# A change to a kernel

A Trainium2 kernel in Tile. Each change is traced through the code before it is run; then its result is given, and at the end why.

## The inputs

From the reference program:

~~~python
kernel_name = 'mk_gnn_ffn_d4_gnn_r16_cf23c2'
~~~

The reference program's inputs, by name, type and shape:

~~~text
x: float32 [625, 512]
src: int32 [10000]
dst: int32 [10000]
edge_weight: float32 [10000]
L0_gnn_W: float32 [512, 512]
L0_gnn_b: float32 [512]
L0_ffn_ln1_g: float32 [512]
L0_ffn_ln1_b: float32 [512]
L0_ffn_Wq: float32 [512, 512]
L0_ffn_bq: float32 [512]
L0_ffn_Wk: float32 [512, 512]
L0_ffn_bk: float32 [512]
L0_ffn_Wv: float32 [512, 512]
L0_ffn_bv: float32 [512]
L0_ffn_Wo: float32 [512, 512]
L0_ffn_bo: float32 [512]
L0_ffn_gate_W: float32 [512, 8]
L0_ffn_gate_b: float32 [8]
L0_ffn_W1: float32 [8, 512, 2048]
L0_ffn_b1: float32 [8, 2048]
L0_ffn_W2: float32 [8, 2048, 512]
L0_ffn_b2: float32 [8, 512]
L1_gnn_W: float32 [512, 512]
L1_gnn_b: float32 [512]
L1_ffn_ln_g: float32 [512]
L1_ffn_ln_b: float32 [512]
L1_ffn_wg_group: float32 [512, 4]
L1_ffn_wg_inner: float32 [4, 512, 8]
L1_ffn_W1: float32 [4, 8, 512, 128]
L1_ffn_b1: float32 [4, 8, 128]
L1_ffn_W2: float32 [4, 8, 128, 512]
L1_ffn_b2: float32 [4, 8, 512]
L1_ffn_gln_g: float32 [4, 512]
L1_ffn_gln_b: float32 [4, 512]
L2_gnn_gate_W: float32 [512, 4]
L2_gnn_gate_b: float32 [4]
L2_gnn_Wl: float32 [4, 2, 512, 512]
L2_gnn_bl: float32 [4, 2, 512]
L2_gnn_Wr: float32 [4, 2, 512, 512]
L2_ffn_W_ih: float32 [4, 2048, 512]
L2_ffn_W_hh: float32 [4, 2048, 512]
L2_ffn_b_ih: float32 [4, 2048]
L2_ffn_b_hh: float32 [4, 2048]
L2_ffn_W_sel: float32 [4, 1536]
L2_ffn_b_sel: float32 [4]
L3_gnn_W1: float32 [512, 1024]
L3_gnn_b1: float32 [1024]
L3_gnn_W2: float32 [1024, 512]
L3_gnn_b2: float32 [512]
L3_ffn_pos_w: float32 [512, 1, 3]
L3_ffn_pos_b: float32 [512]
L3_ffn_qkv_w: float32 [1536, 512]
L3_ffn_qkv_b: float32 [1536]
L3_ffn_wo_w: float32 [512, 512]
L3_ffn_wo_b: float32 [512]
~~~

## The kernel

This version passes the check below. Parts that the changes do not touch are left out, as marked.

~~~python
from contextlib import ExitStack
import concourse.bass as bass
import concourse.tile as tile
from concourse import mybir
from concourse.bass import ds
from concourse._compat import with_exitstack
F32 = mybir.dt.float32
F16 = mybir.dt.float16
BF16 = mybir.dt.bfloat16
I32 = mybir.dt.int32
U32 = mybir.dt.uint32
AF = mybir.ActivationFunctionType
ALU = mybir.AluOpType
AX = mybir.AxisListType
ET = mybir.EngineType
PSUM = bass.MemoryType.PSUM
DRAM = bass.MemoryType.DRAM
N, D, P, NT = 625, 512, 125, 5
KC = D // 128
HALVES = ((0, 313), (313, 312))
EDGES = 10000
EC = EDGES // P
EPS = 1e-5
NEG = -3.0e38
FAR = -1.0e30
HEADS = 8
STEPS = 25
BLOCKS = N // STEPS
# ... lines 29 to 34 stand in the diff
        nc = tc.nc
        pool = lambda name, bufs, **k: stack.enter_context(tc.tile_pool(name=name, bufs=bufs, **k))
        self.keep = pool("keep", 1)
        self.dram = pool("scratch", 1, space=DRAM)
        self.stack = stack
        self.open_mid("right")
        part = self.keep.tile([128, 1], F32, name="part")
        nc.gpsimd.iota(part, pattern=[[0, 1]], base=0, channel_multiplier=1,
                       allow_small_or_imprecise_dtypes=True)
        self.ident = self.keep.tile([128, 128], F32, name="ident")
        nc.vector.tensor_scalar(self.ident, self.iota[:, :128], part, None, op0=ALU.is_equal)
        self.ones = self.keep.tile([128, 128], F32, name="ones")
        nc.vector.memset(self.ones, 1.0)
        nc.sync.dma_start(self.x, ins["x"].rearrange("(t p) d -> p t d", p=P))
        self.graph = {
            k: self.dram.tile([P, NT, N], F32, name=f"graph_{k}") for k in ("weighted", "mean", "sym")
        }
    def open_mid(self, side):
        self.outer, self.inner = (self.stack.enter_context(ExitStack()) for _ in range(2))
        pool = lambda of, name, bufs: of.enter_context(self.tc.tile_pool(name=name + side, bufs=bufs, side=side))
        self.weights = pool(self.outer, "weights", 3)
        self.small = pool(self.outer, "small", 2)
        mid = pool(self.inner, "mid", 1)
        self.iota = mid.tile([128, N], F32, name="iota")
# ... lines 59 to 68 stand in the diff
        self.nc.scalar.dma_start(t, bass.AP(tensor=src.tensor, offset=src.offset, ap=[[0, 128], [1, n]]))
        return t
    def columns(self, pool, ps, src, n, name):
        rows = self.small.tile([128, 128], F32, name="rows")
        self.nc.scalar.dma_start(rows[:n], src)
        return self.flip(pool, ps, rows, n, name)
    def flip(self, pool, ps, rows, n, name):
        pt = ps.tile([128, 512], F32, name="pt")
        self.nc.tensor.transpose(pt[:, :n], rows[:n], self.ident[:n, :n])
        t = pool.tile([128, n], F32, name=name)
        self.nc.vector.tensor_copy(t, pt[:, :n])
        return t
    def rsqrt(self, out, v, shape):
# ... lines 82 to 87 left out
        nc.vector.tensor_scalar(s, s, -0.5, 1.5, op0=ALU.mult, op1=ALU.add)
        nc.vector.tensor_mul(out, out, s)
    def layernorm(self, dst, src, g=None, b=None, st=None):
        nc = self.nc
        mv = self.small.tile([P, NT, 2], F32, name="ln_mv")
        if st is None:
            st = self.small.tile([P, NT, 6], F32, name="ln_st")
            for t in range(NT):
                nc.vector.bn_stats(st[:, t], src[:, t])
        for t in range(NT):
            nc.vector.bn_aggr(mv[:, t], st[:, t])
# ... lines 99 to 102 left out
        for t in range(NT):
            if g is None:
                nc.vector.tensor_scalar(dst[:, t], src[:, t], mv[:, t, 0:1], r[:, t:t + 1],
                                        op0=ALU.subtract, op1=ALU.mult)
            else:
                nc.vector.scalar_tensor_tensor(dst[:, t], src[:, t], mv[:, t, 0:1], g[:P], op0=ALU.subtract, op1=ALU.mult)
                nc.vector.scalar_tensor_tensor(dst[:, t], dst[:, t], r[:, t:t + 1], b[:P], op0=ALU.mult, op1=ALU.add)
    def feature_major(self, ps, dst, src):
        nc = self.nc
        for t in range(NT):
            pt = ps.tile([128, 512], F32, name="pt")
            for k in range(KC):
                nc.tensor.transpose(pt[:, k * P:(k + 1) * P], src[:, t, k * 128:(k + 1) * 128],
                                    self.ident[:P, :P])
            self.copy(t, dst[:, :, t * P:(t + 1) * P], pt[:, :KC * P].rearrange("p (k n) -> p k n", k=KC))
    def copy(self, turn, dst, src):
        if turn % 2:
            self.nc.scalar.copy(dst, src)
        else:
            self.nc.vector.tensor_copy(dst, src)
    def top8(self, values, n, pool):
        nc = self.nc
        mx = pool.tile([P, n, 8], F32, name="top_v")
        at = pool.tile([P, n, 8], U32, name="top_i")
        for i in range(n):
            nc.vector.max(mx[:, i], values[:, i])
            nc.vector.max_index(at[:, i], mx[:, i], values[:, i])
        atf = pool.tile([P, n, 8], F32, name="top_f")
        nc.vector.tensor_copy(atf, at)
        return mx, atf
    def one_hot(self, out, atf, i, weight, n):
# ... lines 134 to 136 left out
        nc.vector.tensor_tensor(out, out, weight.to_broadcast([P, n, 8]), ALU.mult)
# ... lines 138 to 145 left out
    def aggregate_T(self, ps, dst, m, h):
        for f in range(KC):
            for i, (n0, w) in enumerate(HALVES):
                pa = ps.tile([128, 512], F32, name="pa")
                for s in range(NT):
                    self.nc.tensor.matmul(pa[:, :w], h[:, s, f * 128:(f + 1) * 128], m[:, s, n0:n0 + w],
                                          start=s == 0, stop=s == NT - 1)
                self.copy(i, dst[:, f, n0:n0 + w], pa[:, :w])
# ... lines 154 to 163 left out
    def attention(self, qT, kT, v, wo, scale, topk, finish):
# ... lines 165 to 167 left out
        with ExitStack() as st:
            E = st.enter_context
            work = E(tc.tile_pool(name="att", bufs=2))
# ... lines 171 to 182 left out
            def softmax(i):
# ... lines 184 to 192 left out
                if topk:
                    rest = work.tile([P, 2, N], F32, name="rest")
                    for x in range(2):
                        nc.vector.match_replace(rest[:, x], m8[:, x], sc[x], NEG)
# ... lines 197 to 199 left out
                yield
                if topk:
                    n8 = stat.tile([P, 2, 8], F32, name="n8")
                    for x in range(2):
                        nc.vector.max(n8[:, x], rest[:, x])
                    for x in range(2):
                        nc.vector.match_replace(rest[:, x], n8[:, x], rest[:, x], NEG)
                    for x in range(2):
                        nc.vector.scalar_tensor_tensor(p[:, x], rest[:, x], NEG, p[:, x], op0=ALU.is_equal,
                                                       op1=ALU.mult, accum_out=tot[:, x:x + 1])
                nc.vector.reciprocal(rt, tot)
                for x in range(2):
                    if topk or x:
                        nc.scalar.activation(p[:, x], p[:, x], AF.Copy, scale=rt[:, x:x + 1])
                    else:
                        nc.vector.tensor_scalar(p[:, x], p[:, x], rt[:, x:x + 1], None, op0=ALU.mult)
                state[i] = p
                yield
            def transposes(i, x):
# ... lines 219 to 221 left out
                pt = ps.tile([P, 512], F32, name="ptr")
                for k in range(NT):
                    nc.tensor.transpose(pt[:, k * P:(k + 1) * P] if k < 4 else rest_o[:P, x * 128:x * 128 + P],
                                        p[:, x, k * P:(k + 1) * P], self.ident[:P, :P])
                nc.scalar.copy(pT[:, x, :4], pt[:, :4 * P].rearrange("p (k n) -> p k n", k=4))
                if x:
                    dst, src = pT[:, :, 4], rest_o[:P, :256].rearrange("p (x n) -> p x n", x=2)[:, :, :P]
                    if topk:
                        nc.scalar.copy(dst, src)
                    else:
                        nc.vector.tensor_copy(dst, src)
            def pv(i):
                t, c = turns[i]
                _, pT = state.pop(i)
# ... lines 236 to 249 left out
            def project():
                t, oT = state.pop("done")
                out = [scores[half][:P, 768:1024] for half in range(2)]
                for half in range(2):
                    for k in range(PAIRS):
                        nc.tensor.matmul(out[half], oT[:, k], wo[:, k, half * 256:(half + 1) * 256],
# ... lines 256 to 259 left out
            for i in range(n + 3):
                late = state.pop("late", None)
                step = softmax(i) if i < n else iter((0, 0))
                next(step)
# ... lines 264 to 271 left out
                next(step)
# ... lines 273 to 276 left out
def graph_and_L0_gnn(C):
    nc, tc, I = C.nc, C.tc, C.ins
    W0, W1 = 512, N - 512
    with ExitStack() as st:
        E = st.enter_context
        pool = E(tc.tile_pool(name="g", bufs=1))
        hot = E(tc.tile_pool(name="g_hot", bufs=4))
        pse = E(tc.tile_pool(name="g_ps", bufs=1, space=PSUM))
        ps = E(tc.tile_pool(name="g_ps2", bufs=1, space=PSUM))
        src = pool.tile([P, 2, EC], I32, name="edge_i")
        nc.sync.dma_start(src[:, 0], I["src"].rearrange("(p c) -> p c", p=P))
        nc.sync.dma_start(src[:, 1], I["dst"].rearrange("(p c) -> p c", p=P))
# ... lines 289 to 291 left out
        nc.vector.tensor_copy(ef, src)
        iota = pool.tile([P, N], F16, name="iota16")
        nc.vector.tensor_copy(iota, C.iota[:P])
        part = pool.tile([P, 3, EC], F32, name="part")
        short = pool.tile([P, EC], BF16, name="short")
        for k in range(3):
            nc.vector.tensor_copy(short, ew)
            nc.vector.tensor_copy(part[:, k], short)
            if k < 2:
                nc.vector.tensor_sub(ew, ew, part[:, k])
        count = pool.tile([P, NT, N], F32, name="count")
        weighted = pool.tile([P, NT, N], F32, name="weighted")
        def edge_pass(dst, columns, between):
            wide = [pse.tile([P, W0], F32, name=f"wide{t}") for t in range(NT)]
            rest = [pse.tile([P, 4, 128], F32, name=f"rest{i}") for i in range(2)]
            for c in range(EC):
# ... lines 308 to 310 left out
                for t in range(NT):
                    for k, hd in enumerate(moving):
                        first, last = c == 0 and k == 0, c == EC - 1 and k == len(moving) - 1
                        nc.tensor.matmul(wide[t], hs[:, t * P:(t + 1) * P], hd[:, :W0], start=first, stop=last)
                        nc.tensor.matmul(rest[t // 4][:, t % 4, :W1], hs[:, t * P:(t + 1) * P], hd[:, W0:],
                                         start=first and t % 4 == 0, stop=last, skip_group_check=True)
                if between and c % 5 in (1, 3):
                    between.pop(0)()
            for t in range(NT):
                C.copy(t, dst[:, t, :W0], wide[t])
                C.copy(t + 1, dst[:, t, W0:], rest[t // 4][:, t % 4, :W1])
        def hot_dst(c, k=None):
            hd = hot.tile([P, N], BF16, name="hot_dst", tag=f"hot_dst{k}")
            if k is None:
                nc.vector.tensor_scalar(hd, iota, ef[:, 1, c:c + 1], None, op0=ALU.is_equal)
            else:
                nc.vector.tensor_scalar(hd, iota, ef[:, 1, c:c + 1], part[:, k, c:c + 1],
                                        op0=ALU.is_equal, op1=ALU.mult)
            return hd
        edge_pass(count, lambda c: [hot_dst(c)], [])
        T = lambda shape, name: pool.tile(shape, F32, name=name)
# ... lines 332 to 334 left out
        xn, h = T([P, NT, D], "xn"), T([P, NT, D], "h")
        xT = T([128, KC, N], "xT")
        w = C.weight(I["L0_gnn_WT"].rearrange("(k p) n -> p k n", p=128), KC)
# ... lines 338 to 344 left out
        def targets(n0, w_):
            pr = ps.tile([128, 512], F32, name="pt")
            for s in range(NT):
                nc.tensor.matmul(pr[:P, :w_], C.ones[:P, :P], count[:, s, n0:n0 + w_],
                                 start=s == 0, stop=s == NT - 1)
            nc.vector.tensor_copy(drow[:, n0:n0 + w_], pr[:P, :w_])
# ... lines 351 to 357 left out
        def symmetric(m, t, sq, col, row):
            nc.vector.scalar_tensor_tensor(m[:, t], count[:, t], col[:, t:t + 1], row, op0=ALU.mult, op1=ALU.mult)
            diag = m[:, t, t * P:(t + 1) * P]
            nc.vector.scalar_tensor_tensor(diag, C.ident[:P, :P], sq[:, t:t + 1], diag, op0=ALU.mult, op1=ALU.add)
        ssq, tsq = T([P, NT], "ssq"), T([P, NT], "tsq")
        def source_row(t):
# ... lines 364 to 366 left out
            nc.vector.tensor_scalar(dg, C.ident[:P, :P], scol[:, t:t + 1], None, op0=ALU.mult)
            pr = ps.tile([128, 512], F32, name="pt")
            nc.tensor.matmul(pr[:P, :P], C.ones[:P, :P], dg, start=True, stop=True)
            nc.vector.tensor_copy(srow[:, t * P:(t + 1) * P], pr[:P, :P])
# ... lines 371 to 383 left out
        def turn(t):
            pt = ps.tile([128, 512], F32, name="pt")
            for k in range(KC):
                nc.tensor.transpose(pt[:, k * P:(k + 1) * P], xn[:, t, k * 128:(k + 1) * 128], C.ident[:P, :P])
            nc.scalar.copy(xT[:, :, t * P:(t + 1) * P], pt[:, :KC * P].rearrange("p (k n) -> p k n", k=KC))
        def hidden(t):
            ph = ps.tile([128, 512], F32, name="pt")
# ... lines 391 to 393 left out
            po = ps.tile([128, 512], F32, name="pt")
# ... lines 395 to 415 left out
def L0_ffn(C):
    nc, tc, I = C.nc, C.tc, C.ins
    E8, FF = 8, 2048
    W = lambda name: I["L0_ffn_" + name]
    with ExitStack() as st:
        E = st.enter_context
        pool = E(tc.tile_pool(name="a", bufs=1))
        xn = pool.tile([P, NT, D], F32, name="xn")
        ring = E(tc.tile_pool(name="a_w", bufs=RING))
        parts = [(e, q, n) for e in range(E8) for q in range(4) for n in ("W1", "W2")]
        loaded = {}
        def load(upto):
            for key in parts[len(loaded):upto]:
                e, q, n = key
                src = W(n)[e, :, q * 512:(q + 1) * 512] if n == "W1" else W(n)[e, q * 512:(q + 1) * 512, :]
# ... lines 431 to 436 left out
        with ExitStack() as st2:
# ... lines 438 to 441 left out
            with tc.tile_pool(name="a_ps", bufs=2, space=PSUM) as ps:
# ... lines 443 to 466 left out
            def finish(t, out):
                for half in range(2):
                    part = xn[:, t, half * 256:(half + 1) * 256]
# ... lines 470 to 474 left out
        sel = pool.tile([P, NT, E8], F32, name="sel")
        late = pool.tile([P, NT], F32, name="late")
        most = pool.tile([1, 1], I32, name="most")
        with ExitStack() as st2:
# ... lines 479 to 494 left out
            with tc.tile_pool(name="a_ps3", bufs=2, space=PSUM) as ps:
# ... lines 496 to 502 left out
                pr = pool.tile([P, NT, E8], F32, name="probs")
                nc.vector.tensor_tensor(pr, pg, gb[:P, None, :].to_broadcast([P, NT, E8]), ALU.add)
                mx = pool.tile([P, NT], F32, name="gmax")
# ... lines 506 to 527 left out
                top = pool.tile([1, 1], F32, name="top")
# ... lines 529 to 535 left out
                for h in range(E8 * SLOTS // 512):
                    for k in range(KC):
                        pt = ps.tile([128, 512], F32, name="pt")
# ... lines 539 to 542 left out
                for t in range(NT):
                    dg = C.small.tile([P, P], F32, name="junk")
                    nc.vector.tensor_scalar(dg, C.ident[:P, :P], slot[:, t:t + 1], None, op0=ALU.mult)
                    pt = ps.tile([128, 512], F32, name="pt")
# ... lines 547 to 549 left out
            work = E2(tc.tile_pool(name="a_work", bufs=2))
# ... lines 551 to 555 left out
            def first(e, q):
                load(parts.index((e, q, "W1")) + 1 + RING)
                w1 = loaded[e, q, "W1"]
# ... lines 559 to 568 left out
            def second(e, q):
                load(parts.index((e, q, "W2")) + 1 + RING)
                hid, w2 = state[e, q], loaded[e, q, "W2"]
                if q == 0:
                    state[e] = ps_y.tile([128, D], F32, name="y")
                for c in range(4):
                    nc.tensor.matmul(state[e][:SLOTS], hid[:, c], w2[:, c, :], start=q == 0 and c == 0,
# ... lines 576 to 588 left out
            for i, (e, q) in enumerate(steps):
# ... lines 590 to 596 left out
            for t in range(NT):
                nc.vector.scalar_tensor_tensor(C.x[:, t], acc[t], gv[:, t:t + 1], C.x[:, t], op0=ALU.mult, op1=ALU.add)
        count = nc.values_load(most, min_val=0, max_val=N, skip_runtime_bounds_check_because="a number of nodes")
        with tc.If(count > SLOTS):
            L0_late(C, pool, tT, sel)
def L0_late(C, pool, tT, sel):
    nc, tc = C.nc, C.tc
    E8 = 8
    W = lambda name: C.ins["L0_ffn_" + name]
    with ExitStack() as st:
        E = st.enter_context
        pool = E(tc.tile_pool(name="al", bufs=1))
        out = pool.tile([P, NT, D], F32, name="out")
        with tc.tile_pool(name="al_ps", bufs=2, space=PSUM) as ps:
# ... lines 611 to 613 left out
            for t in range(NT):
                pt = ps.tile([128, 512], F32, name="pt")
                nc.tensor.transpose(pt[:E8, :P], sel[:, t], C.ident[:P, :P])
                nc.vector.tensor_copy(selT[:, t], pt[:E8, :P])
# ... lines 618 to 624 left out
        for e in range(E8):
            acc = [ps_o.tile([P, D], F32, name=f"eo{t}") for t in range(NT)]
            for q in range(4):
                w1 = C.weight(W("W1")[e, :, q * 512:(q + 1) * 512].rearrange("(k p) n -> p k n", p=128), KC)
                w2 = C.weight(W("W2")[e, q * 512:(q + 1) * 512, :].rearrange("(k p) n -> p k n", p=128), KC)
                for c in range(4):
                    f = q * 4 + c
                    hid = hid_pool.tile([128, N], F32, name="hid")
                    for n0, n in HALVES:
                        ph = ps_h.tile([128, 512], F32, name="ph")
                        C.linear_T(ph[:, :n], tT, n0, n, w1, c)
                        nc.scalar.activation(hid[:, n0:n0 + n], ph[:, :n], AF.Gelu_apprx_tanh,
                                             bias=b1[:, e * 16 + f:e * 16 + f + 1])
                    for t in range(NT):
                        nc.tensor.matmul(acc[t], hid[:, t * P:(t + 1) * P], w2[:, c, :],
                                         start=f == 0, stop=f == 15)
            for t in range(NT):
                nc.vector.scalar_tensor_tensor(out[:, t], acc[t], sel[:, t, e:e + 1], out[:, t],
                                               op0=ALU.mult, op1=ALU.add)
        for t in range(NT):
            nc.vector.tensor_add(C.x[:, t], C.x[:, t], out[:, t])
def L1_gnn(C):
    nc, tc, I = C.nc, C.tc, C.ins
    with ExitStack() as st:
        E = st.enter_context
# ... lines 650 to 652 left out
        xn = pool.tile([P, NT, D], F32, name="xn")
        C.layernorm(xn, C.x)
        xT = pool.tile([128, KC, N], F32, name="xT")
        C.feature_major(ps, xT, xn)
        w = C.weight(I["L1_gnn_W"].rearrange("(k p) n -> p k n", p=128), KC)
# ... lines 658 to 663 left out
        for t in range(NT):
# ... lines 665 to 668 left out
            nc.vector.scalar_tensor_tensor(y, y, 0.0, xn[:, t], op0=ALU.max, op1=ALU.add)
            nc.gpsimd.tensor_add(C.x[:, t], C.x[:, t], y)
def L1_ffn(C):
    nc, tc, I = C.nc, C.tc, C.ins
    G, EX, NG = 4, 8, 5
    W = lambda name: I["L1_ffn_" + name]
    with ExitStack() as st:
        E = st.enter_context
# ... lines 677 to 682 left out
        lg = pool.tile([P, NT, NG, EX], F32, name="lg")
        nc.vector.memset(lg, FAR)
        with tc.tile_pool(name="c_ps", bufs=2, space=PSUM) as ps:
# ... lines 686 to 693 left out
            for t in range(NT):
                pg = ps.tile([P, G], F32, name="pg")
                C.linear(pg, xT, t, wg)
                nc.vector.tensor_copy(lg[:, t, G, :G], pg)
                pi = ps.tile([P, G * EX], F32, name="pi")
                C.linear(pi, zT, t, wi.rearrange("p k g e -> p k (g e)"))
                nc.vector.tensor_copy(lg[:, t, :G].rearrange("p g e -> p (g e)"), pi)
            b1 = C.columns(pool, ps, W("b1").rearrange("g e h -> (g e) h"), G * EX, "b1")
        n = NT * NG
        tv, tf = C.top8(lg.rearrange("p t g e -> p (t g) e"), n, pool)
# ... lines 704 to 727 left out
        gates = C.dram.tile([128, N], F32, name="gates")
        with tc.tile_pool(name="c_ps1", bufs=2, space=PSUM) as ps:
            for t in range(NT):
                pt = ps.tile([128, 512], F32, name="pt")
                nc.tensor.transpose(pt[:, :P], wide[:, t].rearrange("p g e -> p (g e)"), C.ident[:P, :P])
                C.copy(t, gT[:, t * P:(t + 1) * P], pt[:, :P])
            nc.sync.dma_start(gates, gT)
# ... lines 735 to 745 left out
        def first(g, ex):
            if ex % 4 == 0:
                w1 = C.weights.tile([128, 4, KC, 128], F32, name="w")
                for e in range(4):
                    nc.sync.dma_start(w1[:, e], W("W1")[g, ex + e].rearrange("(k p) h -> p k h", p=128))
                w2 = C.weight(W("W2")[g, ex:ex + 4].rearrange("e h d -> h e d"), 4)
                state["w"] = w1, w2
            w1, w2 = state["w"]
            iw = iw_pool.tile([128, N], F32, name="iw")
            src = gates[32 * g + ex:32 * g + ex + 1, :]
            nc.sync.dma_start(iw, bass.AP(tensor=src.tensor, offset=src.offset, ap=[[0, 128], [1, N]]))
            hid = hid_pool.tile([128, N], F32, name="hid")
            for n0, w in HALVES:
                ph = ps_h.tile([128, 512], F32, name="ph")
                C.linear_T(ph[:, :w], zT, n0, w, w1[:, ex % 4], 0)
# ... lines 761 to 763 left out
            state[g, ex] = hid, w2[:, ex % 4]
        def second(g, ex):
            hid, w2 = state[g, ex]
# ... lines 767 to 771 left out
            for t in range(NT):
                nc.tensor.matmul(state[g][t], hid[:, t * P:(t + 1) * P], w2, start=False, stop=ex == EX - 1)
            if ex == EX - 1:
                norm(g)
        def norm(g):
# ... lines 777 to 790 left out
            for t in range(NT):
                nc.vector.scalar_tensor_tensor(moe[:, t], moe[:, t], mv[:, t, 0:1], gg[:P], op0=ALU.subtract, op1=ALU.mult)
                nc.vector.scalar_tensor_tensor(C.x[:, t], moe[:, t], r[:, t:t + 1], C.x[:, t], op0=ALU.mult, op1=ALU.add)
        steps = [(g, ex) for g in range(G) for ex in range(EX)]
        for i, step in enumerate(steps):
# ... lines 796 to 799 left out
def L2_gnn(C):
    nc, tc, I = C.nc, C.tc, C.ins
    EX = 4
    W = lambda name: I["L2_gnn_" + name]
    with ExitStack() as st:
        E = st.enter_context
        pool = E(tc.tile_pool(name="d", bufs=1))
        m = C.load_graph(pool, "mean")
        xn = pool.tile([P, NT, D], F32, name="xn")
        C.layernorm(xn, C.x)
        xT = pool.tile([128, KC, N], F32, name="xT")
        aT = pool.tile([128, KC, N], F32, name="aT")
        with tc.tile_pool(name="d_ps", bufs=2, space=PSUM) as ps:
            C.feature_major(ps, xT, xn)
# ... lines 814 to 819 left out
            pr = pool.tile([P, NT, 8], F32, name="probs")
            nc.vector.memset(pr, -1.0)
            p4 = pool.tile([P, NT, EX], F32, name="p4")
            nc.vector.tensor_tensor(p4, pg, gb[:P, None, :].to_broadcast([P, NT, EX]), ALU.add)
            mx = pool.tile([P, NT], F32, name="gmax")
            nc.vector.reduce_max(mx, p4, axis=AX.X)
            nc.vector.tensor_tensor(p4, p4, mx[:, :, None].to_broadcast([P, NT, EX]), ALU.subtract)
            nc.scalar.activation(p4, p4, AF.Exp)
            nc.vector.reduce_sum(mx, p4, axis=AX.X)
            nc.vector.reciprocal(mx, mx)
            nc.vector.tensor_tensor(pr[:, :, :EX], p4, mx[:, :, None].to_broadcast([P, NT, EX]), ALU.mult)
            tv, tf = C.top8(pr, NT, pool)
# ... lines 832 to 837 left out
            C.aggregate_T(ps, aT, m, xn)
        work = E(tc.tile_pool(name="d_work", bufs=2))
        ps_h = E(tc.tile_pool(name="d_ps_h", bufs=3, space=PSUM))
        ps_o = E(tc.tile_pool(name="d_ps_o", bufs=4, space=PSUM))
        for e in range(EX):
            wl, wr = (C.weight(W(n)[e, 0].rearrange("(k p) n -> p k n", p=128), KC) for n in ("Wl", "Wr"))
            hT = work.tile([128, KC, N], F32, name="hT")
            for c in range(KC):
                for n0, w in HALVES:
# ... lines 847 to 849 left out
                    nc.scalar.activation(hT[:, c, n0:n0 + w], ph[:, :w], AF.Relu,
                                         bias=bl[:, e * 8 + c:e * 8 + c + 1])
            wl, wr = (C.weight(W(n)[e, 1].rearrange("(k p) n -> p k n", p=128), KC) for n in ("Wl", "Wr"))
            b1 = C.row_bcast(work, W("bl")[e, 1], D, "bl1")
            hw = work.tile([P, NT, D], F32, name="hw")
            for t in range(NT):
                po = ps_o.tile([P, D], F32, name="po")
                C.linear(po, hT, t, wl)
                C.copy(t, hw[:, t], po)
            for t in range(NT):
                po = ps_o.tile([P, D], F32, name="po")
                C.linear(po, hT, t, wr, stop=False)
                C.aggregate(po, m, t, hw, start=False)
                y = work.tile([P, D], F32, name="y")
                nc.vector.tensor_add(y, po, b1[:P])
                nc.scalar.activation(y, y, AF.Relu, scale=gate[:, t, e:e + 1])
                nc.gpsimd.tensor_add(C.x[:, t], C.x[:, t], y)
def L2_ffn(C):
    nc, tc, I = C.nc, C.tc, C.ins
    S = 4
# ... lines 870 to 876 stand in the diff
        kept = [px.tile([P, D], F32, name=f"x{t}") for t in range(NT - 1)]
        st1 = E(ExitStack())
        pool = st1.enter_context(tc.tile_pool(name="e", bufs=1))
        wp = [pool.tile([128, KC, 3, 4, 3, 128], BF16, name=f"wp{e}") for e in range(S)]
        def load_whh(dst, e, g, s0, n):
            q = ORDER[g]
            nc.sync.dma_start(dst, W("WhhT")[:, e, s0:s0 + n, q * D:(q + 1) * D])
        def split(raw, e, g, s0, s):
            part = lambda i: wp[e][:, s0 + s, i, :, g].rearrange("p j (u r) -> p u j r", r=32)
            left = raw[:, s].rearrange("p (u j r) -> p u j r", u=4, j=4)
            nc.scalar.copy(part(0), left)
            nc.vector.tensor_tensor(left, left, part(0), ALU.subtract)
            nc.scalar.copy(part(1), left)
            nc.vector.tensor_tensor(part(2), left, part(1), ALU.subtract)
        halves = [(e, g, s0) for e in range(S) for g in range(3) for s0 in (0, 2)]
        with ExitStack() as st2:
            E2 = st2.enter_context
            p2 = E2(tc.tile_pool(name="e_in", bufs=1))
            xT = p2.tile([128, KC, N], F32, name="xT")
            kept.append(p2.tile([P, D], F32, name="x4"))
            with tc.tile_pool(name="e_ps", bufs=2, space=PSUM) as ps:
# ... lines 898 to 905 left out
            st3 = E2(ExitStack())
            ps = st3.enter_context(tc.tile_pool(name="e_ps1", bufs=2, space=PSUM))
            wx = pool.tile([128, KC, 8], F32, name="wx")
            nc.scalar.dma_start(wx, W("WselT")[:, 8:12])
            wsel = pool.tile([128, 2, 4, 8], F32, name="wsel")
            nc.scalar.dma_start(wsel.rearrange("p a s e -> p (a s) e"), W("WselT")[:, 0:8])
            b = praw.tile([64, 2, 128], F32, name="raw")
            for i, name in enumerate(("b_ih", "b_hh")):
                nc.scalar.dma_start(b[:, i], W(name))
            nc.vector.tensor_add(b[:, 0], b[:, 0], b[:, 1])
            pt = ps.tile([128, 512], F32, name="pt")
# ... lines 917 to 923 stand in the diff
            nc.scalar.dma_start(bsel[:, :S], bass.AP(tensor=src.tensor, offset=src.offset, ap=[[0, 128], [1, S]]))
# ... lines 925 to 935 stand in the diff
                for g, q in enumerate(ORDER):
                    w = C.weight(W("WihT")[e, :, q * 512:(q + 1) * 512].rearrange("(k p) n -> p k n", p=128), KC)
                    turn = e * 4 + g
                    pieces = []
                    for half in halves[turn * 2:turn * 2 + 2]:
                        raw = praw.tile([128, 2, D], F32, name="raw")
                        load_whh(raw, *half, 2)
                        pieces += [(raw, *half, s) for s in range(2)]
                    for n0, n in HALVES:
                        gt = pgt.tile([128, HALVES[0][1], 4], F32, name="gt")
                        for s in range(4):
# ... lines 947 to 955 left out
                            if s % 2 and pieces:
                                split(*pieces.pop(0))
# ... lines 958 to 966 left out
        wo = [pool.tile([128, KC, D], F32, name=f"wo{e}") for e in range(S)]
        for e in range(S):
            load_whh(wo[e], e, 3, 0, KC)
        state = st1.enter_context(tc.tile_pool(name="e_state", bufs=1))
        with tc.tile_pool(name="e_ps3", bufs=1, space=PSUM) as ps:
            recurrence(C, state, ps, wp, wo, wsel, gx, xs, hist)
        st1.close()
        C.open_mid("left")
        with tc.tile_pool(name="e_ps4", bufs=3, space=PSUM) as ps:
            for t in range(NT):
                pt = ps.tile([P, D], F32, name="pt")
                for s in range(KC):
                    nc.tensor.transpose(pt[:, s * 128:(s + 1) * 128], hist[:, 1 + t * P:1 + (t + 1) * P, s], C.ident)
                if t < NT - 1:
                    nc.scalar.copy(C.x[:, t], kept[t])
                    kept[t] = C.x[:, t]
# ... lines 983 to 993 stand in the diff
    res = t_([128, KC], "res")
    ga, go = t_([128, 12], "ga"), t_([128, 4], "go")
    sfi, so = t_([128, 2, 4], "sfi"), t_([128, 4], "so")
    cg = t_([128, 2, 4], "cg")
    prod = t_([128, 2, 4], "prod")
    th = t_([128, 4], "th")
    wso = t_([128, KC, 8], "wso")
    mx, ix = t_([1, 8], "mx"), t_([1, 8], "ix", U32)
    pa = ps.tile([128, 384], F32, name="pa")
    po = ps.tile([128, 128], F32, name="po")
    lg = ps.tile([1, 8], F32, name="lg")
    spare = ps.tile([128, 512], F32, name="spare")
    nc.vector.memset(hT, 0.0)
    nc.vector.memset(hb, 0.0)
    nc.vector.memset(cg, 0.0)
# ... lines 1009 to 1025 stand in the diff
        with nc.Block() as block:
            @block.sync
            def _(sync):
                for b in range(2, BLOCKS):
# ... lines 1030 to 1041 stand in the diff
                    pe.wait_ge(sem["ws"], 1)
                    pe.wait_ge(sem["th"], 1)
# ... lines 1044 to 1086 stand in the diff
                    act.wait_ge(sem["c"], 1)
# ... lines 1088 to 1120 stand in the diff
                        dve.transpose(col[:, :12, :32], pa.rearrange("p (b r) -> p b r", r=32)).then_inc(sem["ta"])
                        wait("ta")
                        dve.reduce_sum(ga, col[:, :12, ::GAP], axis=AX.X).then_inc(sem["ga"])
                        wait("o")
                        dve.transpose(col[:, 12:, :32], po.rearrange("p (s r) -> p s r", r=32)).then_inc(sem["to"])
                        wait("fig")
                        dve.tensor_tensor(prod, sfi, cg, ALU.mult).then_inc(sem["pr"])
                        wait("to")
                        dve.tensor_tensor(go, col[:, 12:, 0], col[:, 12:, 3 * GAP], ALU.add).then_inc(sem["ao"])
                        wait("pr")
                        dve.tensor_tensor(cg[:, 0], prod[:, 0], prod[:, 1], ALU.add).then_inc(sem["c"])
                        wait("so")
# ... lines 1133 to 1144 stand in the diff
            nc.gpsimd.sem_clear(k)
def L3_gnn(C):
    nc, tc, I = C.nc, C.tc, C.ins
    W = lambda name: I["L3_gnn_" + name]
    K2 = 8
    with ExitStack() as st:
        E = st.enter_context
        pool = E(tc.tile_pool(name="f", bufs=1))
        ps = E(tc.tile_pool(name="f_ps", bufs=2, space=PSUM))
        m = C.load_graph(pool, "sym")
        xn = pool.tile([P, NT, D], F32, name="xn")
# ... lines 1156 to 1163 stand in the diff
        b2 = C.row_bcast(pool, W("b2"), D, "b2")
        hT = pool.tile([128, K2, N], F32, name="hT")
        for j in range(2):
            for c in range(4):
                for n0, w in HALVES:
                    ph = ps.tile([128, 512], F32, name="pa")
                    C.linear_T(ph[:, :w], aT, n0, w, w1[j], c)
                    nc.scalar.activation(hT[:, j * 4 + c, n0:n0 + w], ph[:, :w], AF.Relu,
                                         bias=b1[:, j * 4 + c:j * 4 + c + 1])
        w2.append(C.weight(part("W2", 1), KC))
        hw = pool.tile([P, NT, D], F32, name="hw")
        for t in range(NT):
            po = ps.tile([P, D], F32, name="po")
            C.linear(po, hT[:, 0:4], t, w2[0], stop=False)
            C.linear(po, hT[:, 4:8], t, w2[1], start=False)
# ... lines 1179 to 1185 left out
def L3_ffn(C):
    nc, tc, I = C.nc, C.tc, C.ins
    W = lambda name: I["L3_ffn_" + name]
    with ExitStack() as st:
        E = st.enter_context
# ... lines 1191 to 1194 left out
        with tc.tile_pool(name="h_ps", bufs=2, space=PSUM) as ps:
            xn = pool.tile([P, NT, D], F32, name="xn")
            C.layernorm(xn, C.x)
# ... lines 1198 to 1201 left out
            C.feature_major(ps, xT, xn)
# ... lines 1203 to 1207 left out
            for k in range(KC):
                y, x = yT[:, k], xT[:, k]
                nc.vector.tensor_scalar(y, x, pw[:, k, 1:2], pb[:, k:k + 1], op0=ALU.mult, op1=ALU.add)
                nc.vector.scalar_tensor_tensor(y[:, 1:], x[:, :N - 1], pw[:, k, 0:1], y[:, 1:],
                                               op0=ALU.mult, op1=ALU.add)
                nc.vector.scalar_tensor_tensor(y[:, :N - 1], x[:, 1:], pw[:, k, 2:3], y[:, :N - 1],
                                               op0=ALU.mult, op1=ALU.add)
            col = C.columns(pool, ps, W("qkv_b")[0:1024].rearrange("(c p) -> c p", p=128), 8, "col")
            for j, dst in enumerate((qT, kT)):
                w = C.weight(W("qkv_wT")[:, j * 512:(j + 1) * 512].rearrange("(k p) n -> p k n", p=128), KC)
# ... lines 1218 to 1223 left out
            w = C.weight(W("qkv_wT")[:, 1024:1536].rearrange("(k p) n -> p k n", p=128), KC)
# ... lines 1225 to 1229 left out
        w = C.weight(W("wo_wT").rearrange("(k p) n -> p k n", p=128), KC)
        rows = C.out.rearrange("(t p) d -> t p d", p=P)
        def finish(t, out):
            for half in range(2):
                part = C.x[:, t, half * 256:(half + 1) * 256]
                nc.vector.tensor_add(part, part, out[half])
# ... lines 1236 to 1240 left out
    C = Ctx(tc, ins, out, ctx)
    for phase in PHASES:
        phase(C)
def laid_out(inputs):
# ... lines 1245 to 1247 left out
    def gates(name):
        v = a.pop(name)
        v = v.reshape(4, 4, D, *v.shape[2:])
        return np.stack([v[:, 0], v[:, 1], v[:, 3], v[:, 2]], axis=1).reshape(4, 4 * D, *v.shape[3:])
# ... lines 1252 to 1255 left out
    put("L2_ffn_WihT", gates("L2_ffn_W_ih").transpose(0, 2, 1))
    put("L2_ffn_WhhT", gates("L2_ffn_W_hh").reshape(4, 4 * D, KC, 128).transpose(3, 0, 2, 1))
    put("L2_ffn_b_ih", gates("L2_ffn_b_ih").reshape(64, 128))
    put("L2_ffn_b_hh", gates("L2_ffn_b_hh").reshape(64, 128))
# ... lines 1260 to 1276 left out
~~~

## The check

Each version is built for the chip and then run in the instruction-level simulator with its race detector on. The run must end, and the outputs must be finite and agree with the reference within bounds. A version can fail by a data race, a semaphore race, a deadlock, NaN or inf, wrong values, a read of memory that it has not written, or a refusal by the build. The simulator fills memory that was never written with NaN and refuses most reads of bytes that still belong to an earlier tile. Tile gives a tile its slot at its first write; tiles of one tag take their slots in the order in which the code first writes them, while other ready work may be reordered; a deadlock over slots is found when the kernel is built.

## Change 1, to the kernel above

~~~diff
--- before.py
+++ after.py
@@ -29,6 +29,7 @@
 SLOTS = 128
 RING = 5
 GAP = 11
+ROW = 12
 class Ctx:
     def __init__(self, tc, ins, out, stack):
         self.tc, self.nc, self.ins, self.out = tc, tc.nc, ins, out
@@ -59,10 +60,12 @@
         self.nc.gpsimd.iota(self.iota, pattern=[[1, N]], base=0, channel_multiplier=0,
                             allow_small_or_imprecise_dtypes=True)
         self.x = mid.tile([P, NT, D], F32, name="x")
-    def weight(self, src, a, by=None):
+    def weight(self, src, a, behind=None):
         t = self.weights.tile([128, 2048], F32, name="w")
         v = t.rearrange("p (a b) -> p a b", a=a)
-        (by or self.nc.sync).dma_start(v, src)
+        if behind is not None:
+            self.nc.vector.tensor_copy(t[0:1, 0:1], behind)
+        self.nc.sync.dma_start(v, src)
         return v
     def row_bcast(self, pool, src, n, name, bufs=None):
         t = pool.tile([128, n], F32, name=name, **({"bufs": bufs} if bufs else {}))
@@ -870,7 +873,7 @@
     W = lambda name: I["L2_ffn_" + name]
     ORDER = (1, 0, 3, 2)
     gx = C.dram.tile([S, 4, 128, N * 4], F32, name="gx")
-    xs = C.dram.tile([1, N * 8 + 8], F32, name="xs")
+    xs = C.dram.tile([1, (N + 1) * ROW], F32, name="xs")
     with ExitStack() as st:
         E = st.enter_context
         px = E(tc.tile_pool(name="e_px", bufs=1, space=PSUM))
@@ -917,7 +920,9 @@
             nc.tensor.transpose(pt[:, :64], b[:, 0], C.ident[:64, :64])
             bias = p2.tile([128, 64], F32, name="bias")
             nc.vector.tensor_copy(bias, pt[:, :64])
-            sel = p2.tile([P, NT, 8], F32, name="sel")
+            sel = p2.tile([P, NT, ROW], F32, name="sel")
+            nc.vector.memset(sel, 0.0)
+            top, at = p2.tile([P, NT, 8], F32, name="top"), p2.tile([P, NT, 8], U32, name="at")
             bsel = p2.tile([128, 8], F32, name="bsel")
             nc.vector.memset(bsel, FAR)
             src = W("b_sel")
@@ -925,11 +930,15 @@
             for t in range(NT):
                 pt = ps.tile([128, 512], F32, name="pt")
                 C.linear(pt[:P, :8], xT, t, wx)
-                nc.vector.tensor_add(sel[:, t], pt[:P, :8], bsel[:P])
+                nc.vector.tensor_add(sel[:, t, :8], pt[:P, :8], bsel[:P])
             nc.vector.memset(sel[0:1, 0, 0:1], 0.0)
             nc.vector.memset(sel[0:1, 0, 1:8], FAR)
-            nc.scalar.dma_start(xs[0, :N * 8].rearrange("(t p e) -> p t e", p=P, e=8), sel)
-            nc.scalar.dma_start(xs[:, N * 8:], sel[0:1, 0])
+            for t in range(NT):
+                nc.vector.max(top[:, t], sel[:, t, :8])
+                nc.vector.max_index(at[:, t], top[:, t], sel[:, t, :8])
+            nc.vector.tensor_copy(sel[:, :, 8], at[:, :, 0])
+            nc.scalar.dma_start(xs[0, :N * ROW].rearrange("(t p e) -> p t e", p=P, e=ROW), sel)
+            nc.scalar.dma_start(xs[:, N * ROW:], sel[0:1, 0])
             st3.close()
             ps = E2(tc.tile_pool(name="e_ps2", bufs=4, space=PSUM))
             for e in range(S):
@@ -983,11 +992,12 @@
                 nc.vector.tensor_add(C.x[:, t], kept[t], pt)
 def recurrence(C, pool, ps, wp, wo, wsel, gx, xs, hist):
     nc, tc = C.nc, C.tc
-    S = 4
+    S, FIRST = 4, 4
     t_ = lambda shape, name, dtype=F32: pool.tile(shape, dtype, name=name)
     gxb = [t_([128, S * 4, STEPS, 4], f"gxb{i}") for i in range(2)]
-    xsb = [t_([1, STEPS * 8 + 8], f"xsb{i}") for i in range(2)]
+    xsb = [t_([1, (STEPS + 1) * ROW], f"xsb{i}") for i in range(2)]
     xrow = t_([1, 8], "xrow")
+    gi = t_([1, 1], "gi", U32)
     hT = t_([128, KC], "hT")
     col = t_([128, 16, 3 * GAP + 1], "col")
     hb = t_([128, KC, 2 * GAP + 1], "hb", BF16)
@@ -1009,17 +1019,19 @@
     nc.vector.memset(pa, 0.0)
     nc.vector.memset(po, 0.0)
     one = C.ones[0:1, 0:1]
-    names = "x lg mx ix st gs a ta ga fig o to ao pr c so ws th h h1 r hb".split()
+    names = "g x lg mx ix dx pc gs a ta ga fig o to ao pr c so ws th h r hb".split()
     sem = {k: nc.alloc_semaphore(f"lstm_{k}") for k in names}
     nums = [getattr(v, "num", v) for v in sem.values()]
     assert nums == list(range(nums[0], nums[0] + len(nums))), nums
     every = range(nums[0], nums[0] + len(nums))
+    for k in ("cl", "go", "ga0"):
+        sem[k] = nc.alloc_semaphore(f"lstm_{k}")
     loaded = [nc.alloc_semaphore(f"lstm_dma{i}") for i in range(2)]
     free = [nc.alloc_semaphore(f"lstm_free{i}") for i in range(2)]
     def fetch(b):
         return (nc.sync.dma_start(gxb[b % 2].rearrange("p a u c -> p a (u c)"),
                                   gx[:, :, :, b * STEPS * 4:(b + 1) * STEPS * 4].rearrange("s q p f -> p (s q) f")),
-                nc.sync.dma_start(xsb[b % 2], xs[0:1, b * STEPS * 8:(b + 1) * STEPS * 8 + 8]))
+                nc.sync.dma_start(xsb[b % 2], xs[0:1, b * STEPS * ROW:((b + 1) * STEPS + 1) * ROW]))
     fetch(0)
     fetch(1)
     with tc.tile_critical():
@@ -1030,12 +1042,24 @@
                     sync.wait_ge(free[b % 2], b // 2)
                     for d in fetch(b):
                         d.then_inc(loaded[b % 2], 16)
+            @block.gpsimd
+            def _(pool):
+                with pool.Fori(0, N):
+                    pool.wait_ge(sem["dx"], 1)
+                    pool.wait_ge(sem["pc"], 1)
+                    pool.sem_clear(every)
+                    pool.sem_inc(sem["cl"])
+                    pool.sem_inc(sem["go"])
+                    pool.sem_inc(sem["ga0"])
             @block.tensor
             def _(pe):
-                with pe.Fori(0, N):
+                name = lambda k: f"lstm_pe_{k}"
+                body = lambda k: nc.body(name(k), valid_engines=[ET.PE])
+                cell = pe.alloc_register("lstm_cell")
+                guess = pe.alloc_register("lstm_guess")
+                def logits():
                     pe.wait_ge(sem["x"], 1)
                     pe.matmul(lg, one, xrow, start=True, stop=False)
-                    pe.matmul(spare[:, :256], C.ident, wo[0][:, 0, :256], start=True, stop=True)
                     pe.wait_ge(sem["c"], 1)
                     for s in range(KC):
                         pe.matmul(lg, cg[:, 0, s:s + 1], wsel[:, 1, s], start=False, stop=False)
@@ -1044,43 +1068,70 @@
                     for s in range(KC):
                         m = pe.matmul(lg, th[:, s:s + 1], wso[:, s], start=False, stop=s == KC - 1)
                     m.then_inc(sem["lg"])
-                    pe.matmul(spare[:, :448], C.ident, wo[0][:, 0, :448], start=True, stop=True)
-                    pe.wait_ge(sem["ix"], 1)
-                    cell = nc.values_load(ix[0:1, 0:1], engines=(ET.PE,), min_val=0, max_val=S - 1,
-                                          skip_runtime_bounds_check_because="the argmax of four")
-                    pe.wait_ge(sem["hb"], 1)
-                    def gates(e):
-                        for s in range(KC):
-                            for i in range(3):
-                                for j in range(4):
-                                    m = pe.matmul(pa[32 * j:32 * j + 2 * GAP + 1], hb[:, s],
-                                                  wp[e][:, s, i, j].rearrange("p g n -> p (g n)"),
-                                                  start=s == i == 0, stop=s == KC - 1 and i == 2)
-                                if s == 0 and i == 2:
-                                    pe.sem_clear(every)
-                                    pe.sem_inc(sem["st"])
-                        m.then_inc(sem["a"])
+                def turn(e, parts):
+                    for k in parts:
+                        s, i = divmod(k, 3)
+                        for j in range(4):
+                            m = pe.matmul(pa[32 * j:32 * j + 2 * GAP + 1], hb[:, s],
+                                          wp[e][:, s, i, j].rearrange("p g n -> p (g n)"), start=k == 0, stop=k == 11,
+                                          skip_group_check=True)
+                    return m
+                def tree(reg, k, to):
+                    pe.br_lt(reg, 2, on_true=name(k + "01"), on_false=name(k + "23"))
+                    with body(k + "01"):
+                        pe.br_lt(reg, 1, on_true=name(to(0)), on_false=name(to(1)))
+                    yield
+                    with body(k + "23"):
+                        pe.br_lt(reg, 3, on_true=name(to(2)), on_false=name(to(3)))
+                    yield
+                def guessed(e):
+                    with body(f"guess{e}"):
+                        logits()
+                        pe.wait_ge(sem["hb"], 1)
+                        turn(e, range(FIRST - 1))
+                        pe.wait_ge(sem["ix"], 1)
+                        pe.reg_load(cell, ix[0:1, 0:1])
+                        turn(e, range(FIRST - 1, FIRST))
+                        pe.br_eq(cell, e, on_true=name(f"rest{e}"), on_false=name("missed"))
+                    with body(f"rest{e}"):
+                        turn(e, range(FIRST, FIRST + 1)).then_inc(sem["pc"])
+                        turn(e, range(FIRST + 1, 11))
+                        pe.wait_ge(sem["cl"], 1).then_inc(sem["cl"], -1)
+                        turn(e, range(11, 12)).then_inc(sem["a"])
                         for s in range(KC):
                             for j in range(4):
                                 m = pe.matmul(po[32 * j:32 * j + 1].rearrange("p (u r) -> p u r", r=32), hT[:, s:s + 1],
                                               wo[e][:, s].rearrange("p (u j r) -> p j u r", u=4, j=4)[:, j],
                                               start=s == 0, stop=s == KC - 1)
                         m.then_inc(sem["o"])
-                    with pe.If(cell < 2):
-                        with pe.If(cell < 1):
-                            gates(0)
-                        with pe.Else():
-                            gates(1)
-                    with pe.Else():
-                        with pe.If(cell < 3):
-                            gates(2)
-                        with pe.Else():
-                            gates(3)
+                        pe.br(name("next"))
+                def missed(e):
+                    with body(f"again{e}"):
+                        turn(e, range(FIRST))
+                        pe.br(name(f"rest{e}"))
+                with pe.Fori(0, N):
+                    pe.matmul(spare[:, :256], C.ident, wo[0][:, 0, :256], start=True, stop=True)
+                    pe.wait_ge(sem["g"], 1)
+                    pe.reg_load(guess, gi[0:1, 0:1])
+                    for half in enumerate(tree(guess, "guess", lambda e: f"guess{e}")):
+                        for e in (2 * half[0], 2 * half[0] + 1):
+                            guessed(e)
+                    with body("missed"):
+                        again = tree(cell, "again", lambda e: f"again{e}")
+                        next(again)
+                    for e in (0, 1):
+                        missed(e)
+                    next(again)
+                    for e in (2, 3):
+                        missed(e)
+                    nc.switch_bb(name("next"))
+                logits()
             @block.scalar
             def _(act):
                 for _ in range(N):
+                    act.wait_ge(sem["ga0"], 1).then_inc(sem["ga0"], -1)
                     act.wait_ge(sem["ga"], 1)
-                    act.activation(sfi.rearrange("p g s -> p (g s)"), ga[:, 0:8], AF.Sigmoid).then_inc(sem["ga"], -1)
+                    act.activation(sfi.rearrange("p g s -> p (g s)"), ga[:, 0:8], AF.Sigmoid)
                     act.activation(cg[:, 1], ga[:, 8:12], AF.Tanh).then_inc(sem["fig"])
                     act.wait_ge(sem["ao"], 1)
                     act.activation(so, go, AF.Sigmoid).then_inc(sem["so"])
@@ -1088,33 +1139,34 @@
                     act.activation(th, cg[:, 0], AF.Tanh).then_inc(sem["th"])
             @block.vector
             def _(dve):
-                wait = lambda k: dve.wait_ge(sem[k], 1)
+                wait = lambda k, n=1: dve.wait_ge(sem[k], n)
+                def index():
+                    wait("lg")
+                    dve.max(mx, lg).then_inc(sem["mx"])
+                    wait("mx")
+                    dve.max_index(ix, mx, lg).then_inc(sem["ix"])
+                def of_inputs(b, u):
+                    row = xsb[b % 2]
+                    dve.tensor_copy(gi, row[:, ds(u * ROW + 8, 1)]).then_inc(sem["g"])
+                    dve.tensor_copy(xrow, row[:, ds(u * ROW, 8)]).then_inc(sem["x"])
+                of_inputs(0, 0)
+                dve.memset(cg, 0.0).then_inc(sem["c"])
+                dve.memset(wso, 0.0).then_inc(sem["ws"])
+                dve.memset(th, 0.0).then_inc(sem["th"])
+                dve.memset(hb[:, :, 0], 0.0).then_inc(sem["hb"])
+                index()
                 for b in range(BLOCKS):
                     if b >= 2:
                         dve.wait_ge(loaded[b % 2], 32 * (b // 2))
                     gxs = gxb[b % 2].rearrange("p (e g) u c -> p e g u c", e=S)
-                    if b == 0:
-                        dve.tensor_copy(xrow, xsb[0][:, 0:8]).then_inc(sem["x"])
-                        dve.memset(cg, 0.0).then_inc(sem["c"])
-                        dve.memset(wso, 0.0).then_inc(sem["ws"])
-                        dve.memset(th, 0.0).then_inc(sem["th"])
-                        dve.memset(hb[:, :, 0], 0.0).then_inc(sem["h1"])
                     with dve.Fori(0, STEPS) as u:
-                        wait("lg")
-                        dve.max(mx, lg).then_inc(sem["mx"])
-                        wait("mx")
-                        dve.max_index(ix, mx, lg).then_inc(sem["ix"])
-                        wait("h1")
-                        dve.tensor_tensor(res, hT, hb[:, :, 0], ALU.subtract).then_inc(sem["r"])
-                        dve.tensor_tensor(hb[:, :, GAP], hT, hb[:, :, 0], ALU.subtract).then_inc(sem["r"])
-                        dve.wait_ge(sem["r"], 2)
-                        dve.tensor_tensor(hb[:, :, 2 * GAP], res, hb[:, :, GAP], ALU.subtract).then_inc(sem["hb"])
-                        wait("st").then_inc(sem["st"], -1)
+                        wait("ix").then_inc(sem["dx"])
                         cell = nc.values_load(ix[0:1, 0:1], engines=(ET.DVE,), min_val=0, max_val=S - 1,
                                               skip_runtime_bounds_check_because="the argmax of four")
+                        wait("go").then_inc(sem["go"], -1)
                         dve.tensor_copy(col[:, :, 3 * GAP], gxs[:, ds(cell, 1), :, ds(u, 1), :].rearrange("p a g u c -> p (a g) (u c)")
                                         ).then_inc(sem["gs"])
-                        dve.tensor_copy(xrow, xsb[b % 2][:, ds(u * 8 + 8, 8)]).then_inc(sem["x"])
+                        of_inputs(b, u + 1)
                         wait("gs")
                         dve.tensor_copy(hist[:, ds(u + b * STEPS, 1)].rearrange("p a k -> p (a k)"), hT)
                         wait("a")
@@ -1133,12 +1185,16 @@
                         dve.tensor_tensor(wso, wsel[:, 0], so[:, :, None].to_broadcast([128, KC, 8]), ALU.mult
                                           ).then_inc(sem["ws"])
                         wait("th")
+                        dve.tensor_tensor(hb[:, :, 0], th, so, ALU.mult).then_inc(sem["h"])
                         dve.tensor_tensor(hT, th, so, ALU.mult).then_inc(sem["h"])
-                        wait("h")
-                        dve.tensor_copy(hb[:, :, 0], hT).then_inc(sem["h1"])
+                        wait("h", 2)
+                        dve.tensor_tensor(res, hT, hb[:, :, 0], ALU.subtract).then_inc(sem["r"])
+                        dve.tensor_tensor(hb[:, :, GAP], hT, hb[:, :, 0], ALU.subtract).then_inc(sem["r"])
+                        wait("r", 2)
+                        dve.tensor_tensor(hb[:, :, 2 * GAP], res, hb[:, :, GAP], ALU.subtract).then_inc(sem["hb"])
+                        index()
                     if b < BLOCKS - 2:
                         dve.drain().then_inc(free[b % 2])
-                dve.wait_ge(sem["h"], 1)
                 dve.tensor_copy(hist[:, N], hT)
         nc.gpsimd.drain()
         for k in list(sem.values()) + loaded + free:
@@ -1156,8 +1212,8 @@
         C.layernorm(xn, C.x)
         part = lambda n, j: (W(n)[:, j * 512:(j + 1) * 512] if n == "W1" else W(n)[j * 512:(j + 1) * 512, :]
                              ).rearrange("(k p) n -> p k n", p=128)
-        w1 = [C.weight(part("W1", j), KC, nc.scalar) for j in range(2)]
-        w2 = [C.weight(part("W2", 0), KC, nc.scalar)]
+        w1 = [C.weight(part("W1", j), KC, xn[0:1, NT - 1, 0:1]) for j in range(2)]
+        w2 = [C.weight(part("W2", 0), KC, xn[0:1, NT - 1, 0:1])]
         aT = pool.tile([128, KC, N], F32, name="aT")
         C.aggregate_T(ps, aT, m, xn)
         b1 = C.columns(pool, ps, W("b1").rearrange("(c p) -> c p", p=128), K2, "b1")
~~~

### Trace

1. Hunks in order.
   - `ROW = 12` is a new constant.
   - `weight` loses `by` and gains `behind`: one VectorE write into the tile, then a sync DMA (tag "w").
   - `xs` becomes `[1, (N + 1) * ROW]`, and `sel` becomes `[P, NT, 12]`, cleared first. New `top` and `at`. `sel[:, :, 8]` holds an index, and two DMAs go to `xs`.
   - `xsb` is widened and `gi` (U32) is new.
   - Semaphores: `st` and `h1` go; `g`, `dx`, `pc` join `every`; `cl`, `go`, `ga0` sit outside it. The clear moves from TensorE to GpSimd.
   - TensorE: hand-made branch tree, gates started on a guess, a restart on a miss, one `logits()` after the loop.
   - ScalarE: waits `ga0`, and no longer decrements `ga`.
   - VectorE: `index()` and the hb split move to the end of the trip.
   - `L3_gnn`: three weights are loaded through `behind`.

2. Shapes of `xs`. (N+1)·12 = 7512. The main store fills `:7500` as 5·125·12, and the tail takes 12 elements from `sel[0:1, 0]`, which is [1,12]. `fetch(b)` reads b·300 up to (b·25+26)·12, so 312 elements, which matches `xsb` (26·12). At b=24 the end is 626·12 = 7512, in bounds. In a block `of_inputs(b, u + 1)` at u=24 reads 308 for the guess and 300..307 for the row, both below 312. Every column of `sel` is written: 0..7 by the add, 8 by the copy, 9..11 by the memset. No unwritten bytes reach DRAM.

3. Guess values. `max` and `max_index` run over 8 columns, of which 4..7 carry `FAR` from `bsel`. Row 0 is overwritten with 0 then `FAR` before the maxima, so its guess is 0. `tensor_copy(sel[:, :, 8], at[:, :, 0])` turns U32 into F32, and `gi` turns it back; 0..3 survives both exactly. A wrong guess costs only the restart.

4. Space. Growth is 416 B per `xsb` buffer plus `gi`. During the recurrence the printed tiles give: `wp` 4·36864 = 147456; `wo` 4·8192 = 32768; `wx` and `wsel` 384; `gxb` 12800; `xsb` 2496; `hist`, if 626·4 fp32, 10016; `col` 2176; `hb` 192; small state padded to 32 B about 576; `keep` 1056. The sum is 209920 B against about 208 KiB, so about 3 KiB remains. Left-out tiles could matter, but nothing printed exceeds it. In `e_in` the growth is 416 B with slots padded to 32 B; that total cannot be formed.

5. Who clears, and is every wait behind the clear? GpSimd waits `dx` and `pc`, then `sem_clear(every)`. VectorE raises `dx` on its `wait("ix")`, after all its waits of the previous trip (`a`, `ta`, `o`, `fig`, `to`, `pr`, `so`, `th`, `h`, `r`, `lg`, `mx`). TensorE raises `pc` on matmul k=4, after waiting `g`, `x`, `c`, `ws`, `th`, `hb`, `ix`. ScalarE's last waits, `ao` and `c`, precede its `th` activation, and VectorE waits `th`. So each wait on the old values is before the clear.

6. Can an increment slip ahead of the clear? VectorE's next increments (`gs`, `g`, `x`) come after `wait("go").then_inc(sem["go"], -1)`. TensorE, between `pc` and `cl`, issues k=5..10 with no increment; `a` is on k=11, after `wait_ge(sem["cl"], 1)`. ScalarE raises `fig` only after `ga0` and `ga`. Without `ga0` it could meet last trip's `ga` = 1; the wait on `ga0`, raised after the clear, shuts that out.

7. The three tokens themselves. Each is raised once per trip and lowered once by its waiter. The next raise needs a new `dx` and `pc`. `pc` of trip u+1 follows the TensorE decrement of `cl`; `dx` follows the decrement of `go`; `th`, waited by VectorE, follows ScalarE's decrement of `ga0`. They never reach 2.

8. First trip for progress. Before its loop VectorE raises `g`, `x`, `c`, `ws`, `th`, `hb` and then waits `lg` in `index()`. TensorE waits `g`, branches to guess0, runs `logits()` with all four waits met, and raises `lg`. VectorE raises `mx` and `ix`. TensorE has `hb`, runs k=0..2, sees `ix`, loads `cell`, runs k=3, branches, and raises `pc` at k=4. VectorE raises `dx`. GpSimd clears and releases three engines. No cycle.

9. Last trip and counts. `logits()` runs 625 times plus once after the loop, 626; `index()` runs 1 + 625. `x` is raised 626 times and waited 626 times. GpSimd, TensorE and ScalarE run N = 625 trips, and VectorE 25·25 = 625. The surplus `g` and `hb` at the end meet no wait. The final `lg` is served by the trailing `logits()`, whose inputs trip 624 raised after its clear.

10. Memory hazards of the speculation. Does TensorE write `pa` while VectorE still reads it? The early matmuls follow `wait_ge(sem["hb"], 1)`, and `hb` comes long after `wait("ta")`. `po` is written after `cl`, and its reader ended before `to`. `lg` is restarted after `x`, raised after VectorE's `wait("ix")`. `pa`, `po`, `lg` and `spare` are separate PSUM tiles, hence separate banks.

11. SBUF side. `gi` is overwritten only after `go`, which needs `pc`, behind `reg_load(guess, ...)`. `xrow`, `th`, `wso` and `cg` are read by matmuls that finish before `lg`. `hb[:, :, 0]` is overwritten after `wait("a")`, `hT` after `wait("o")`. `ix` is next overwritten in the following `index()`, after both loads.

12. Accumulation on a miss. A wrong guess leaves k=0..3 of the wrong expert in `pa`. `again{e}` begins with k=0, `start=k == 0`, in each of the four quadrants; the Trainium skill's PSUM page says such a matmul clears the bits of its bank and quadrants and overwrites. Then `rest{e}` adds k=4..11. On a hit k runs 0..2, 3, 4, 5..10, 11: all twelve, once. The open group is covered by `skip_group_check=True`.

13. Branch layout. `tree` leaves each `with body` before it yields, so `guess01`, `guess0`, `rest0` and so on are siblings; `again01` opens inside `missed` and closes before it ends. Names do not repeat: guess01/23, guess0..3, rest0..3, missed, again01/23, again0..3, next. Every path ends at `next`, where `switch_bb` resumes. How the builder treats a nested `body` is not printed.

14. Same-engine VectorE dependencies. The Trainium skill's Vector page says a read straight after a write on that engine needs a wait. Both products raise `h` and `wait("h", 2)` precedes the subtractions; `wait("r", 2)` precedes the third piece; `mx` is waited before `max_index`; the final `hist[:, N]` copy comes after `h`. `hb[:, :, 0]` rounds the same product as `hT`, so the split stays consistent.

15. `L3_gnn`. `behind` is [1,1] from `xn`, written by `layernorm` before. The copy and the DMA hit one tile, so Tile orders them. Three tiles fill three slots; the fourth comes after w1's readers. No slot cycle.

16. Weighing. No fault was found on the printed lines. The riskiest access is the GpSimd clear of `every` beside running TensorE work, closed by `pe.wait_ge(sem["cl"], 1).then_inc(sem["cl"], -1)` before `a`, with `go` and `ga0` for the others. What remains is the builder's handling of raw blocks and the thin space margin. The forecast is that the version passes.

Verdict before the run: it passes the check (chance of passing: 79 in 100).

### Result

The version passed the check. It also gave the right result on a Trainium2 chip.

## Why change 1 passed

A near version failed with a semaphore race:

~~~text
SemaphoreRace: PE (I-13595) waits for semaphore $107 lstm_cl >= 1 but is not ordered after Pool (I-13515) (cleared it to 0), which can make it false again: on hardware the wait may pass before that, after it, or never.
~~~

From that version to this one:

~~~diff
--- before.py
+++ after.py
@@ -1020,10 +1020,10 @@
     nc.vector.memset(po, 0.0)
     one = C.ones[0:1, 0:1]
-    names = "g x lg mx ix dx pc cl gs a ta ga fig o to ao pr c so ws th h r hb".split()
+    names = "g x lg mx ix dx pc gs a ta ga fig o to ao pr c so ws th h r hb".split()
     sem = {k: nc.alloc_semaphore(f"lstm_{k}") for k in names}
     nums = [getattr(v, "num", v) for v in sem.values()]
     assert nums == list(range(nums[0], nums[0] + len(nums))), nums
     every = range(nums[0], nums[0] + len(nums))
-    for k in ("go", "ga0"):
+    for k in ("cl", "go", "ga0"):
         sem[k] = nc.alloc_semaphore(f"lstm_{k}")
     loaded = [nc.alloc_semaphore(f"lstm_dma{i}") for i in range(2)]
@@ -1097,5 +1097,5 @@
                         turn(e, range(FIRST, FIRST + 1)).then_inc(sem["pc"])
                         turn(e, range(FIRST + 1, 11))
-                        pe.wait_ge(sem["cl"], 1)
+                        pe.wait_ge(sem["cl"], 1).then_inc(sem["cl"], -1)
                         turn(e, range(11, 12)).then_inc(sem["a"])
                         for s in range(KC):
~~~

The easiest place to break is TensorE's wait for the GpSimd clear. After raising `pc` TensorE keeps running matmuls k=5..10, and only the `cl` wait holds back k=11, which raises `a`, until `pool.sem_clear(every)` is done. In the near version `cl` was itself in `every` and its wait lowered nothing. After trip 0 it therefore stayed at 1. In trip 1 TensorE could reach `pe.wait_ge(sem["cl"], 1)` before the clear, pass on the old 1 and raise `a`, which the late clear would then erase, leaving VectorE waiting for `a` (not run). The message names this pair: the PE wait on `lstm_cl >= 1` "is not ordered after Pool (I-13515) (cleared it to 0)".

Here `cl` sits outside `every`, and `pe.wait_ge(sem["cl"], 1).then_inc(sem["cl"], -1)` consumes each raise. `cl` is back at 0 when TensorE begins its next trip, and the only raise is `pool.sem_inc(sem["cl"])`, after the clear. That raise needs a new `pc`, which TensorE gives only after its decrement, so nothing can lower `cl` under a wait before that wait passes. `go` and `ga0` are already consumed this way for VectorE and ScalarE. The deciding rule comes from the message: a wait must be ordered after a clear that can make it false, or before it, as the waits in step 5 are.

The trace in hindsight. The forecast was right. Steps 6 and 7 decided it: no increment passes ahead of the clear, and each of the three tokens is lowered by its waiter before it can be raised again. Step 16 named the very line the near version lacked. Step 7 did not spell out what a token left at 1 would allow for `cl`; step 6 did so only for `ga`.

Step 5's list of VectorE waits leaves out `gs`, also waited before `dx`; its conclusion stands. The sum of 209920 B recounts. The result settles for this build the doubts of steps 4 and 13: space and the nested `body` layout. Step 4 rested partly on left-out tiles, with `hist` guessed as 626·4 fp32.

To carry over. When one engine bulk-clears semaphores and then releases others, check that each release token is lowered by its own waiter before the next clear, so that a value left from the last trip cannot pass the wait before the clear.
